# A change to a kernel

A Trainium2 kernel in raw Bass. Each change is traced through the code before it is run; then its result is given, and at the end why.

## The inputs

The reference program's inputs, by name, type and shape:

~~~text
x: float32 [4, 512, 256]
ctx_1024: float32 [4, 512, 256]
fside_Bx16xSxS2_0: float32 [4, 16, 512, 512]
fside_SxS2_0: float32 [512, 512]
mask_Bx1xSxS2_ik1: int32 [4, 1, 512, 512]
mask_BxS2_bf0: bool [4, 512]
L0_xattn_Wq: float32 [256, 256]
L0_xattn_Wk: float32 [256, 256]
L0_xattn_Wv: float32 [256, 256]
L0_xattn_Wo: float32 [256, 256]
L0_ffn_Wq: float32 [256, 256]
L0_ffn_bq: float32 [256]
L0_ffn_Wk: float32 [256, 256]
L0_ffn_bk: float32 [256]
L0_ffn_Wv: float32 [256, 256]
L0_ffn_bv: float32 [256]
L0_ffn_Wo: float32 [256, 256]
L0_ffn_bo: float32 [256]
L0_ffn_router_w: float32 [256, 1]
L0_ffn_router_b: float32 [1]
L0_ffn_W1: float32 [4, 256, 1024]
L0_ffn_b1: float32 [4, 1024]
L0_ffn_W2: float32 [4, 1024, 256]
L0_ffn_b2: float32 [4, 256]
L0_ffn_ln1_g: float32 [256]
L0_ffn_ln1_b: float32 [256]
L0_ffn_ln2_g: float32 [256]
L0_ffn_ln2_b: float32 [256]
L1_xattn_Wq: float32 [256, 256]
L1_xattn_bq: float32 [256]
L1_xattn_Wk: float32 [256, 256]
L1_xattn_bk: float32 [256]
L1_xattn_Wv: float32 [256, 256]
L1_xattn_bv: float32 [256]
L1_xattn_Wo: float32 [256, 256]
L1_xattn_bo: float32 [256]
L1_ffn_gate_w: float32 [256, 16]
L1_ffn_gate_b: float32 [16]
L1_ffn_ew1: float32 [16, 256, 512]
L1_ffn_ew3: float32 [16, 256, 512]
L1_ffn_ew2: float32 [16, 512, 256]
L1_ffn_sw1: float32 [2, 256, 512]
L1_ffn_sw3: float32 [2, 256, 512]
L1_ffn_sw2: float32 [2, 512, 256]
~~~

## The kernel

This version passes the check below. Parts that the changes do not touch are left out, as marked.

~~~python
from contextlib import ExitStack
import concourse.bass as bass
from concourse import mybir
from concourse.alu_op_type import AluOpType as ALU
F32 = mybir.dt.float32
F32R = mybir.dt.float32r
BF16 = mybir.dt.bfloat16
I32 = mybir.dt.int32
U32 = mybir.dt.uint32
ACT = mybir.ActivationFunctionType
AX = mybir.AxisListType.X
P = 128
B, S, D, H = 4, 512, 256, 16
# ... lines 14 to 16 left out
NT = N // P
ST = S // P
# ... lines 19 to 47 left out
def steps(eng, step, trips, behind=2, body=4):
# ... lines 49 to 58 left out
def need(eng, sem, value):
    if not isinstance(value, int) or value > 0:
        eng.wait_ge(sem, value)
# ... lines 62 to 68 left out
        self.eng, self.sem, self.base, self.k, self.loop, self.rate = eng, sem, 0, 0, None, 0
# ... lines 70 to 83 left out
class Program:
    def __init__(self, nc, t, out):
        self.nc, self.t, self.out, self.ctx = nc, t, out, ExitStack()
        self.n_sem, self.used = 0, []
    def sem(self, name, ctx=None):
        self.n_sem += 1
        self.used.append(self.nc.alloc_semaphore(f"{name}_{self.n_sem}"))
        return self.used[-1]
# ... lines 92 to 113 left out
        def _(eng):
            for b in range(B):
                eng.dma_start(self.x[:, b * ST:(b + 1) * ST, :], self.t["x"][b].rearrange("(t p) d -> p t d", p=P)).then_inc(s_x[b], 16)
        @block.gpsimd
        def _(eng):
            eng.memset(self.ident[:], 0.0).then_inc(s_c, 1)
            eng.wait_ge(s_c, 1)
            eng.affine_select(out=self.ident[:], in_=self.ident[:], compare_op=ALU.not_equal, fill=1.0,
                              base=0, pattern=[[-1, P]], channel_multiplier=1).then_inc(s_c, 1)
            eng.memset(self.zeros[:], 0.0)
        @block.vector
        def _(eng):
            eng.memset(self.q[AUX:AUX + 1].bitcast(F32), 1.0)
            eng.memset(self.k[AUX:AUX + 1].bitcast(F32), -1e-9)
# ... lines 128 to 130 left out
    def normalise(self, block, chain_sem, s_mv, s_rs, s_z, dst, src, ctx, gain=None, shift=None, before=None, ready=None):
# ... lines 132 to 135 left out
        def _(eng):
# ... lines 137 to 149 left out
            for b in range(B):
                rows = range(b * ST, (b + 1) * ST)
                if gain is None:
                    for n in rows:
                        chain(eng.tensor_scalar(dst[:, n, :], src[:, n, :], mv[:, n, 0:1], rs[:, n:n + 1],
                                                ALU.subtract, ALU.mult))
                else:
                    if b == 0:
                        ready(eng)
                    for n in rows:
                        chain(eng.scalar_tensor_tensor(out=dst[:, n, :], in0=src[:, n, :], scalar=mv[:, n, 0:1], in1=gain[:],
                                                       op0=ALU.subtract, op1=ALU.mult))
                    chain.wait()
                    for n in rows:
                        chain(eng.scalar_tensor_tensor(out=dst[:, n, :], in0=dst[:, n, :], scalar=rs[:, n:n + 1], in1=shift[:],
                                                       op0=ALU.mult, op1=ALU.add))
# ... lines 166 to 172 left out
    def norm_and_transpose(self, block, ctx, bank, banks, src, nat, featT, before=None):
        s_ch, s_mv, s_rs, s_z, s_tr, s_ev = (self.sem(n, ctx) for n in ("s_ch", "s_mv", "s_rs", "s_z", "s_tr", "s_ev"))
        rs = self.normalise(block, s_ch, s_mv, s_rs, s_z, nat, src, ctx, before=before)
        def tensor(eng, tenant_gone=None):
# ... lines 177 to 187 left out
        def _(eng):
            self.deviations(eng, s_mv, s_rs, rs)
# ... lines 190 to 195 left out
    def project(self, src, nat, qT, kvT, context, wq, wk, wv, bq, bk, bv, q_scale, QS, KS, VS, VW, mask=None, common=None, first=False, ring=None):
        nc = self.nc
        with ExitStack() as ctx:
# ... lines 199 to 229 left out
            with nc.Block() as block:
# ... lines 231 to 311 left out
                def _(eng):
# ... lines 313 to 321 left out
                    for n, (x, c, m) in enumerate(jobs):
                        eng.wait_ge(s_p, n + 1)
                        need(eng, s_lo, n - 1)
                        eng.tensor_scalar(whole[:, n % 2, :], pj[:, n % 4, :], bias[:, x, m:m + 1], q_scale if x == 0 else 1.0,
                                          ALU.add, ALU.mult).then_inc(s_t, 1)
# ... lines 327 to 336 left out
                        if common is not None and n % ST == ST - 1:
# ... lines 338 to 340 left out
                            eng.tensor_scalar(low[:, b], pad[:, b], 3.0e38, 10.0, ALU.mult, ALU.mult).then_inc(s_low, 1)
                            eng.wait_ge(s_low, b + 1)
                            eng.scalar_tensor_tensor(out=com[:, b], in0=am[:], scalar=-0.5,
                                                     in1=low[:, b].unsqueeze(1).to_broadcast([P, ST, S]), op0=ALU.mult, op1=ALU.add)\
                               .then_inc(s_com, 1)
                @block.scalar
                def _(eng):
                    for n in range(len(jobs)):
                        if n == n_first:
                            take(eng)
                        eng.wait_ge(s_t, n + 1)
                        need(eng, s_st[n % 4], stored[n % 4][n])
                        eng.copy(hi[:, n % 4, :], rows_of(n)).then_inc(s_hi, 1)
                @block.gpsimd
                def _(eng):
                    eng.memset(V[:, :, :, DK:VW], 1.0).then_inc(s_pad, 1)
                    if ring is not None:
                        rq, rk = ring
                        eng.wait_ge(s_pad, 1)
                        eng.memset(rq[AUX:SHIFT].bitcast(F32), 0.0).then_inc(s_pad, 1)
                        eng.wait_ge(s_pad, 2)
                        eng.memset(rk[AUX:SHIFT].bitcast(F32), 0.0).then_inc(s_pad, 1)
                        eng.wait_ge(s_pad, 3)
                        eng.memset(rk[SHIFT:SHIFT + 1].bitcast(F32), -1.0)
# ... lines 365 to 392 left out
    def finish_group(self, eng, pB, rec, O, g, s_b, s_r, s_n):
# ... lines 394 to 398 left out
        eng.tensor_tensor(O[:, b * ST:(b + 1) * ST, h * DK:(h + GROUP) * DK].rearrange("p t (h d) -> p t h d", d=DK),
                          o[:, :, :, 0:DK], rec[:].to_broadcast([P, ST, GROUP, DK]), ALU.mult).then_inc(s_n, 1)
    def attention_turned(self, QS, KS, VS, VW, O, mask=None, common=None, side=None):
        nc = self.nc
        with ExitStack() as ctx:
# ... lines 404 to 422 left out
            names = ("s_s", "s_x", "s_nm", "s_pad", "s_p", "s_t", "s_ea", "s_ed", "s_o", "s_oc", "s_b", "s_r", "s_n", "s_m")
            s_s, s_x, s_nm, s_pad, s_p, s_t, s_ea, s_ed, s_o, s_oc, s_b, s_r, s_n, s_m = (self.sem(n, ctx) for n in names)
# ... lines 425 to 432 left out
            with nc.Block() as block:
                @block.sync
                def _(eng):
# ... lines 436 to 453 left out
                    for i in range(NBH):
                        if i % 2 == 1 and i + 3 < NBH:
                            pair = (i + 3) // 2
                            need(eng, s_s, 8 * (pair - 1))
# ... lines 458 to 469 left out
                def _(eng):
                    if not per_group:
                        for i in range(NBH):
                            slot, turn = bias_of(i)
                            b = i // H
                            if i % H == 0:
                                eng.wait_ge(s_c[b % 2], 16 * (b // 2 + 1))
                            eng.wait_ge(s_f[slot], 16 * (turn + 1))
                            eng.tensor_tensor(M[:, slot], C[:, b % 2], M[:, slot], ALU.subtract).then_inc(s_m, 1)
                @block.tensor
                def _(eng):
                    def scores(i, qt):
# ... lines 482 to 490 left out
                        eng.matmul(pS[:, qt % 2, :], of, by, start=True, stop=True).then_inc(s_s, 1)
# ... lines 492 to 531 left out
                def _(eng):
# ... lines 533 to 536 left out
                    for i in range(NBH + BEHIND + GROUP):
                        if i < NBH:
# ... lines 539 to 545 left out
                            for qt in range(ST):
                                eng.wait_ge(s_s, 4 * i + qt + 1)
                                eng.tensor_tensor_reduce(X[:, i % 3, qt, :], pS[:, qt % 2, :], M[:, slot, qt, :],
                                                         2.0 if mask is None else 1.0, HIGHEST if mask is None else LOWEST,
                                                         ALU.add if mask is None else ALU.mult, ALU.min if mask is None else ALU.max,
                                                         mx[:, i % 3, qt:qt + 1]).then_inc(s_x, 1)
                            if mask is not None:
                                eng.wait_ge(s_x, 4 * (i + 1))
                                eng.tensor_scalar(nm[:, i % 3, :], mx[:, i % 3, :], -1.0, None, ALU.mult).then_inc(s_nm, 1)
# ... lines 555 to 591 left out
    def attention_direct(self, QS, KS, VS, VW, O, ring):
        nc = self.nc
        LAG = 6
        with ExitStack() as ctx:
# ... lines 596 to 607 left out
            names = ("s_s", "s_x", "s_pad", "s_nt", "s_nc", "s_t", "s_e", "s_o", "s_oc", "s_b", "s_r", "s_n")
            s_s, s_x, s_pad, s_nt, s_nc, s_t, s_e, s_o, s_oc, s_b, s_r, s_n = (self.sem(n, ctx) for n in names)
# ... lines 610 to 612 left out
            with nc.Block() as block:
# ... lines 614 to 640 left out
                def _(eng):
                    def scores(i, qt):
# ... lines 643 to 647 left out
                        eng.matmul(pS[:, qt % 2, :], q[0:AUX + 1, slot, j, qt * P:(qt + 1) * P], k[0:AUX + 1, slot, j, :],
                                   start=True, stop=True).then_inc(s_s, 1)
# ... lines 650 to 695 left out
                def _(eng):
                    eng.memset(pO[:], 0.0).then_inc(s_pad, 1)
                    for i in range(LAST):
                        if i < NBH:
                            pair, j = divmod(i, 2)
                            if j == 0:
                                need(eng, s_nt, pair - 1)
                            for qt in range(ST):
                                eng.wait_ge(s_s, 4 * i + qt + 1)
                                eng.tensor_reduce(nm[:, pair % 2, j * ST + qt:j * ST + qt + 1], pS[:, qt % 2, :], AX, ALU.min).then_inc(s_x, 1)
                        g, kt = divmod(i - LAG - GROUP, GROUP)
                        if kt == 1 and 0 < g <= NG:
                            self.finish_group(eng, pB, rec, O, g - 1, s_b, s_r, s_n)
# ... lines 709 to 731 left out
    def output(self, O, wo, bo, base, dst):
        nc = self.nc
        with ExitStack() as ctx:
# ... lines 735 to 738 left out
            py = self.ps("py", [P, 4, 512], ctx)
            s_w, s_tr, s_ev, s_y, s_a, s_b = (self.sem(n, ctx) for n in ("s_w", "s_tr", "s_ev", "s_y", "s_a", "s_b"))
            with nc.Block() as block:
                @block.sync
                def _(eng):
                    eng.dma_start(w[:], wo.rearrange("(k p) n -> p k n", p=P)).then_inc(s_w, 16)
                    if bo is not None:
                        eng.dma_start(brow[:], bo.partition_broadcast(P)).then_inc(s_w, 16)
                @block.tensor
                def _(eng):
# ... lines 749 to 758 left out
                    for b in range(B):
# ... lines 760 to 762 left out
                        for j in range(ST):
                            n = b * ST + j
                            need(eng, s_a, n - 3)
# ... lines 766 to 768 left out
                            ins.then_inc(s_y, 1)
                @block.scalar
                def _(eng):
                    for n in range(B * KD):
                        b, k = divmod(n, KD)
                        eng.wait_ge(s_tr, n + 1)
                        need(eng, s_y, (b - 1) * ST)
                        eng.copy(OT[:, b % 2, k, :], bank[:, n % 4, :]).then_inc(s_ev, 1)
                @block.vector
                def _(eng):
                    if bo is not None:
                        eng.wait_ge(s_w, 32)
                        for b in range(B):
                            rows = slice(b * ST, (b + 1) * ST)
                            eng.tensor_tensor(dst[:, rows, :], base[:, rows, :], brow[:].unsqueeze(1).to_broadcast([P, ST, D]),
                                              ALU.add).then_inc(s_b, 1)
                        eng.wait_ge(s_b, B)
                    src = base if bo is None else dst
                    for n in range(NT):
                        eng.wait_ge(s_y, n + 1)
                        eng.tensor_tensor(dst[:, n, :], src[:, n, :], py[:, n % 4, 0:D], ALU.add).then_inc(s_a, 1)
    def route_top1(self, src, xx, gain, shift, slot, tile_expert, XS):
        nc, t = self.nc, self.t
        with ExitStack() as ctx:
# ... lines 793 to 811 left out
            s_ch2, s_id = self.sem("s_ch2", ctx), self.sem("s_id", ctx)
            with nc.Block() as block:
                @block.sync
                def _(eng):
                    for dst, srcd in ((grow, gain), (brow, shift), (rb, t["L0_ffn_router_b"])):
                        eng.dma_start(dst[:], srcd.partition_broadcast(P)).then_inc(s_w, 16)
                    eng.dma_start(rw[:], t["L0_ffn_router_w"].rearrange("d o -> (d o)").partition_broadcast(P)).then_inc(s_w, 16)
                    eng.wait_ge(s_id, 3)
                    eng.dma_start(XS.rearrange("(p r) d -> p r d", p=P), blank[:]).then_inc(s_zero, 16)
# ... lines 821 to 823 left out
                def _(eng):
                    self.deviations(eng, s_mv, s_rs, rs)
                @block.vector
                def _(eng):
# ... lines 828 to 832 left out
                    for n in range(NT):
                        do(eng.tensor_tensor_reduce(junk[:, n, :], xx[:, n, 0:D], rw[:], 1.0, 0.0, ALU.mult, ALU.add, key[:, n:n + 1]))
# ... lines 835 to 864 left out
                    then(eng.tensor_tensor(w[:], w[:], oh[:], ALU.mult))
# ... lines 866 to 877 left out
                def _(eng):
                    eng.wait_ge(s_c, 5)
                    eng.wait_ge(s_oh, 1)
                    rhs = ohb[:].rearrange("p e n -> p (e n)")
                    eng.matmul(ps[:, 0, 0:E0 * NT], tri[:], rhs, start=True, stop=True)
                    eng.matmul(ps[:, 1, 0:E0 * NT], ones[:], rhs, start=True, stop=True).then_inc(s_p, 1)
                @block.gpsimd
                def _(eng):
                    eng.iota(xx[:, :, D:ROW].bitcast(I32), pattern=[[P, NT], [0, 1]], base=0, channel_multiplier=1).then_inc(s_id, 1)
                    eng.memset(blank[:, :, 0:D], 0.0).then_inc(s_id, 1)
                    eng.iota(blank[:, :, D:ROW].bitcast(I32), pattern=[[1, L0_SLOTS // P], [0, 1]], base=N,
                             channel_multiplier=L0_SLOTS // P).then_inc(s_id, 1)
# ... lines 890 to 902 left out
    def top1_tiles(self, tile_expert, XS, YS):
        nc, t = self.nc, self.t
        MF = FF0 // P
        with ExitStack() as ctx:
# ... lines 907 to 916 left out
            py = self.ps("py", [P, 2, 512], ctx)
            s_x, s_xt, s_h, s_hv, s_ha, s_y, s_yb = (self.sem(n, ctx) for n in ("s_x", "s_xt", "s_h", "s_hv", "s_ha", "s_y", "s_yb"))
# ... lines 919 to 921 left out
            with nc.Block() as block:
                @block.sync
                def _(eng):
                    def step(at):
                        i, u, par = at.i, at.half, at.odd
                        if inside(i, L0_TILES):
                            need(eng, s_y, i - 3)
# ... lines 929 to 941 left out
                def _(eng):
                    def step(at):
                        i, par = at.i, at.odd
                        a = at.back(1)
                        if inside(a.i, L0_TILES):
                            eng.wait_ge(s_h, a.i * 2 + 1)
                            need(eng, s_y, a.i - 1)
                            for m in range(MF // 2):
                                ins = eng.activation(hT[:, a.odd, m, :], ph[:, a.odd * 2, m * P:(m + 1) * P], ACT.Relu, bias=b1[:, a.slot, m:m + 1])
                            ins.then_inc(s_ha, 1)
                        if inside(i, L0_TILES):
                            eng.wait_ge(s_x, i + 1)
                            need(eng, s_h, (i - 1) * 2)
                            eng.copy(xT[:, par].rearrange("p k n -> p (k n)"), px[:, par, 0:KD * P]).then_inc(s_xt, 1)
                    steps(eng, step, L0_TILES, behind=1)
                @block.gpsimd
                def _(eng):
                    for i in range(L0_TILES):
                        eng.wait_ge(s_yb, i + 1)
                        eng.indirect_dma_start(out=YS, out_offset=bass.IndirectOffsetOnAxis(ap=xs[:, i % 4, D:ROW].bitcast(U32), axis=0),
                                               in_=ys[:, i % 2, :], in_offset=None).then_inc(s_st[i % 2], 16)
                    for s in s_st:
                        eng.wait_ge(s, 16 * L0_TILES // 2)
                @block.vector
                def _(eng):
                    def step(at):
                        i, par = at.i, at.odd
                        a = i - 1
                        if inside(a, L0_TILES):
                            eng.wait_ge(s_y, a + 1)
# ... lines 972 to 974 left out
                        if inside(i, L0_TILES):
                            eng.wait_ge(s_h, i * 2 + 2)
                            need(eng, s_y, i - 1)
# ... lines 978 to 984 left out
                def _(eng):
# ... lines 986 to 994 left out
                    def step(at):
# ... lines 996 to 1000 left out
                        if inside(b.i, L0_TILES):
# ... lines 1002 to 1007 left out
                            ins.then_inc(s_y, 1)
# ... lines 1009 to 1017 left out
    def combine_top1(self, xx, YS, gain, shift, x):
        nc = self.nc
        with ExitStack() as ctx:
# ... lines 1021 to 1023 left out
            s_g = [self.sem("s_g", ctx) for _ in range(B)]
            with nc.Block() as block:
                @block.sync
                def _(eng):
                    for b in range(B):
                        eng.dma_start(y[:, b * ST:(b + 1) * ST, :], YS[b * S:(b + 1) * S].rearrange("(t p) d -> p t d", p=P)).then_inc(s_g[b], 16)
                    eng.dma_start(grow[:], gain.partition_broadcast(P)).then_inc(s_w, 16)
                    eng.dma_start(brow[:], shift.partition_broadcast(P)).then_inc(s_w, 16)
                def before(eng, chain, b):
                    eng.wait_ge(s_g[b], 16)
# ... lines 1034 to 1039 left out
                def _(eng):
                    self.deviations(eng, s_mv, s_rs, rs)
                @block.vector
                def _(eng):
                    eng.wait_ge(s_z, B)
                    eng.tensor_tensor(x[:], x[:], y[:], ALU.add)
# ... lines 1046 to 1052 left out
                def _(eng):
                    take_rows(eng)
# ... lines 1055 to 1058 left out
                def _(eng):
                    def between():
                        if counts:
                            counts.pop(0)(eng)
                    turn_rows(eng)
                    eng.wait_ge(s_zT, KD * B)
                    choose(eng)
                    shared(eng, range(0, 1), lambda: None)
                    counts[:0] = [lambda eng: None] * 3 + [turn]
                    shared(eng, range(1, B), between)
                    while counts:
                        between()
    def top2_gate(self, block, ctx, pt, zT, w_k, oh, lgG, asG):
# ... lines 1072 to 1086 left out
        def _(eng):
            eng.dma_start(gw[:], t["L1_ffn_gate_w"].rearrange("(k p) e -> p k e", p=P)).then_inc(s_w, 16)
            eng.dma_start(gb[:], t["L1_ffn_gate_b"].partition_broadcast(P)).then_inc(s_w, 16)
        @block.gpsimd
        def _(eng):
            eng.iota(rev[:], pattern=[[-1, E1]], base=E1, channel_multiplier=0,
                     allow_small_or_imprecise_dtypes=True).then_inc(s_c, 1)
# ... lines 1094 to 1107 left out
        def _(eng):
            eng.wait_ge(s_d, 1)
            eng.activation(sc[:], tmp[:], ACT.Exp).then_inc(s_e, 1)
        @block.vector
        def _(eng):
# ... lines 1113 to 1125 left out
            then(eng.tensor_tensor(sc[:], sc[:], per_token(m), ALU.mult))
            then(eng.tensor_tensor(sc[:], sc[:], per_expert(gb), ALU.add))
            for k in range(TOPK):
                then(eng.tensor_reduce(m[:], sc[:], AX, ALU.max))
                then(eng.tensor_tensor(tmp[:], sc[:], per_token(m), ALU.is_equal))
                then(eng.tensor_tensor(tmp[:], tmp[:], per_expert(rev), ALU.mult))
                then(eng.tensor_reduce(m[:], tmp[:], AX, ALU.max))
                then(eng.tensor_tensor(oh[:, k], per_expert(rev), per_token(m), ALU.is_equal))
                then(eng.tensor_tensor(tmp[:], oh[:, k], lg[:], ALU.mult))
                then(eng.tensor_reduce(w_k[:, k, :], tmp[:], AX, ALU.add))
                if k + 1 < TOPK:
                    then(eng.scalar_tensor_tensor(out=sc[:], in0=oh[:, k], scalar=LOWEST, in1=sc[:], op0=ALU.mult, op1=ALU.add))
# ... lines 1138 to 1149 left out
    def top2_capacity(self, block, ctx, pt, lgG, asG, oh, scatter):
# ... lines 1151 to 1158 left out
        before = self.sb("before", [P, P], ctx=ctx)
# ... lines 1160 to 1166 left out
        def _(eng):
            do = Chain(eng, s_c)
            do(eng.iota(own[:], pattern=[[N, TOPK], [P, NT]], base=DROP_ROW, channel_multiplier=1,
                        allow_small_or_imprecise_dtypes=True))
            do(eng.iota(e_of[:], pattern=[[0, 1]], base=0, channel_multiplier=1))
            do(eng.memset(before[:], 0.0))
            def near(a, groups):
                do.wait()
                do(eng.affine_select(out=a[:], in_=a[:], compare_op=ALU.not_equal, fill=1.0, base=groups * E1,
                                     pattern=[[-1, P]], channel_multiplier=1))
            for groups in range(1, P // E1):
                near(before, groups)
            do.wait()
            do(eng.tensor_copy(same[:], before[:]))
            for groups in range(0, -(P // E1), -1):
                near(same, groups)
            self.n_setup = do.value()
# ... lines 1184 to 1197 left out
        def _(eng):
# ... lines 1199 to 1205 left out
                eng.wait_ge(s_r, asked + 1 + (0 if i is None else i))
            def count(src, than, op, i=None):
                add(eng.tensor_scalar(t0[:], src[:], than, 0.0, op, ALU.add, accum_out=cnt[:]), i)
            def search(src):
                then(eng.memset(cand[:], 32768.0))
                then(eng.memset(bit[:], 32768.0))
                with eng.Fori(0, BITS) as i:
                    do.enter(i, 3)
                    count(src, cand[:, 0:1], ALU.is_ge, i)
                    then(eng.tensor_scalar(gain[:], total, want[:, 0:1], 0.5, ALU.is_ge, ALU.subtract))
                    then(eng.scalar_tensor_tensor(out=cand[:], in0=gain[:], scalar=bit[:, 0:1], in1=cand[:], op0=ALU.mult, op1=ALU.add))
                    then(eng.tensor_scalar(bit[:], bit[:], 0.5, None, ALU.mult))
                    do.leave(BITS)
                then(eng.tensor_scalar(thr[:], cand[:], -0.5, None, ALU.add))
            bits = lgG[:].rearrange("p h t -> p (h t)").bitcast(I32)
            chosen = asG[:].rearrange("p h t -> p (h t)")
            then(eng.tensor_scalar(flip[:], bits, 31, None, ALU.arith_shift_right))
            then(eng.tensor_scalar(flip[:], flip[:], -2147483648, None, ALU.bitwise_or))
            then(eng.tensor_tensor(flip[:], flip[:], bits, ALU.bitwise_xor))
            then(eng.tensor_scalar(t0[:].bitcast(I32), flip[:], 16, 0xffff, ALU.logical_shift_right, ALU.bitwise_and))
            then(eng.tensor_copy(hi[:], t0[:].bitcast(I32)))
            then(eng.tensor_scalar(t1[:].bitcast(I32), flip[:], 0xffff, None, ALU.bitwise_and))
            then(eng.tensor_copy(lo[:], t1[:].bitcast(I32)))
            then(eng.scalar_tensor_tensor(out=hi[:], in0=hi[:], scalar=1.0, in1=chosen, op0=ALU.add, op1=ALU.mult))
            then(eng.tensor_scalar(hi[:], hi[:], -1.0, None, ALU.add))
            then(eng.memset(want[:], float(CAP)))
            eng.wait_ge(s_c, self.n_setup)
            then(eng.tensor_scalar(e_of[:], e_of[:], E1 - 1, None, ALU.bitwise_and))
            then(eng.tensor_copy(first[:], e_of[:]))
            then(eng.tensor_scalar(first[:], first[:], float(CAP), -1.0, ALU.mult, ALU.add))
            search(hi)
            asked += BITS
            count(hi, thr[:, 0:1], ALU.is_gt)
            asked += 1
            then(eng.tensor_tensor(want[:], want[:], total, ALU.subtract))
            then(eng.tensor_scalar(t1[:], hi[:], thr[:, 0:1], None, ALU.is_equal))
            then(eng.scalar_tensor_tensor(out=lo[:], in0=lo[:], scalar=1.0, in1=t1[:], op0=ALU.add, op1=ALU.mult))
            then(eng.tensor_scalar(lo[:], lo[:], -1.0, None, ALU.add))
            then(eng.tensor_copy(hi[:], t0[:]))
            search(lo)
            asked += BITS
            count(lo, thr[:, 0:1], ALU.is_gt)
            asked += 1
            then(eng.tensor_tensor(want[:], want[:], total, ALU.subtract))
            then(eng.tensor_tensor(hi[:], hi[:], t0[:], ALU.add))
            add(eng.tensor_scalar(lo[:], lo[:], thr[:, 0:1], 0.0, ALU.is_equal, ALU.add, accum_out=cnt[:]))
            asked += 1
            then(eng.tensor_copy(off[:], total))
            zeros = self.zeros[:, 0:2 * P]
            then(eng.tensor_tensor_scan(t1[:], lo[:], zeros, off[:, 0:1], ALU.add, ALU.add))
            then(eng.tensor_scalar(t1[:], t1[:], want[:, 0:1], None, ALU.is_le))
            then(eng.tensor_tensor(t1[:], t1[:], lo[:], ALU.mult))
            then(eng.tensor_tensor(t0[:], hi[:], t1[:], ALU.add))
            add(eng.tensor_reduce(cnt[:], t0[:], AX, ALU.add))
            then(eng.tensor_tensor(off[:], first[:], total, ALU.add))
            then(eng.tensor_tensor_scan(t1[:], t0[:], zeros, off[:, 0:1], ALU.add, ALU.add))
            eng.sem_inc(s_k, 1)
            eng.wait_ge(s_t, 1)
            for x, dst in enumerate((pos, kept)):
                for h in range(2):
                    do(eng.tensor_copy(dst[:].rearrange("p (g h) e -> p h g e", h=2)[:, h],
                                       pt[:, x, h * P:(h + 1) * P].rearrange("p (g e) -> p g e", e=E1)))
            do.wait()
            for k in range(TOPK):
                then(eng.tensor_tensor(tmp[:], oh[:, k], pos[:], ALU.mult))
                then(eng.tensor_reduce(pk[:, k, :], tmp[:], AX, ALU.add))
                then(eng.tensor_tensor(tmp[:], oh[:, k], kept[:], ALU.mult))
                then(eng.tensor_reduce(kk[:, k, :], tmp[:], AX, ALU.add))
            then(eng.tensor_tensor(idx[:], pk[:], own[:], ALU.subtract))
            then(eng.tensor_tensor(idx[:], idx[:], kk[:], ALU.mult))
            then(eng.tensor_tensor(idx[:], idx[:], own[:], ALU.add))
            then(eng.tensor_copy(scatter[:], idx[:]))
            eng.sem_inc(s_ix, 1)
        return parts, s_ix
    def shared(self, block, ctx, z, zT, out, scatter, s_ix, XS, YS):
        t = self.t
        MF = FSH // P
        w1, w3 = (self.sb(n, [P, KD, FSH], ctx=ctx) for n in ("w1", "w3"))
        w2 = self.sb("w2", [P, MF, D], ctx=ctx)
        act, p3c = (self.sb(n, [P, 2, S], ctx=ctx) for n in ("act", "p3c"))
# ... lines 1286 to 1292 stand in the diff
            for w, src in ((w1, t["L1_ffn_sw1"]), (w3, t["L1_ffn_sw3"])):
                for k in range(KD):
                    eng.dma_start(w[:, k].rearrange("p (s f) -> p s f", s=NSH),
                                  src[:, k * P:(k + 1) * P, :].rearrange("s p f -> p s f")).then_inc(s_w, 16)
            eng.dma_start(w2[:], t["L1_ffn_sw2"].rearrange("s (m p) d -> p (s m) d", p=P)).then_inc(s_w, 16)
            eng.wait_ge(s_id, 3)
            eng.dma_start(XS[0:L1_SLOTS].rearrange("(p r) d -> p r d", p=P), blank[:]).then_inc(s_zero, 16)
# ... lines 1300 to 1310 stand in the diff
                                     start=(m == 0), stop=(m == MF - 1))
                    if m == MF // 2:
                        between()
                ins.then_inc(s_y, 1)
                between()
        def tensor(eng, batches, between):
            for c in batches:
                if c == 0:
                    eng.wait_ge(s_w, 80)
                for m in range(MF):
                    q = c * MF + m
                    need(eng, s_a, (q - 1) * 2)
                    for w, bank in ((w1, p1), (w3, p3)):
                        for k in range(KD):
                            ins = eng.matmul(bank[:, q % 2, :], w[:, k, m * P:(m + 1) * P], zT[:, k, c * S:(c + 1) * S],
                                             start=(k == 0), stop=(k == KD - 1))
                        if w is w1:
                            between()
                    ins.then_inc(s_h, 1)
                    between()
                if c:
                    down(eng, c - 1, between)
                if c == B - 1:
                    down(eng, c, between)
        @block.scalar
        def _(eng):
            def take(c):
                for j in range(ST):
                    n = c * ST + j
                    eng.wait_ge(s_y, n + 1)
                    eng.copy(out[:, n, :], py[:, n % 2, 0:D]).then_inc(s_x, 1)
            for c in range(B):
# ... lines 1343 to 1349 stand in the diff
                    take(c - 1)
            take(B - 1)
        def dispatch(eng, k, n):
            if k == 0 and n == 0:
                eng.wait_ge(s_ix, 1)
                eng.wait_ge(s_zero, 32)
            eng.indirect_dma_start(out=XS, out_offset=bass.IndirectOffsetOnAxis(ap=scatter[:, k, n:n + 1], axis=0),
                                   in_=z[:, n, :], in_offset=None).then_inc(s_s, 16)
        @block.gpsimd
        def _(eng):
            eng.iota(z[:, :, D:ROW].bitcast(I32), pattern=[[P, NT], [0, 1]], base=0, channel_multiplier=1).then_inc(s_id, 1)
# ... lines 1361 to 1375 stand in the diff
            eng.wait_ge(s_id2, 1)
# ... lines 1377 to 1382 stand in the diff
        MF = FF1 // P
        NTL = len(CAP_TILES)
        with ExitStack() as ctx:
            w1, w3 = (self.sb(n, [P, 4, KD, FF1], ctx=ctx) for n in ("w1", "w3"))
            w2 = self.sb("w2", [P, 4, MF, D], ctx=ctx)
            xs = self.sb("xs", [P, 4, NTL, ROW], ctx=ctx)
            xT = self.sb("xT", [P, 2, KD, CAP], ctx=ctx)
            act = self.sb("act", [P, 2, CAP], ctx=ctx)
            g = self.sb("g", [P, 2, MF, CAP], ctx=ctx)
            ys = self.sb("ys", [P, 2, NTL, D], ctx=ctx)
            px = self.ps("px", [P, KD, 512], ctx)
            p1 = self.ps("p1", [P, 2, 512], ctx)
            p3 = self.ps("p3", [P, 2, 512], ctx)
            py = self.ps("py", [P, 2, 512], ctx)
            s_x, s_xt, s_h, s_a, s_g, s_y, s_yb = (self.sem(n, ctx) for n in ("s_x", "s_xt", "s_h", "s_a", "s_g", "s_y", "s_yb"))
            s_w = [self.sem("s_w", ctx) for _ in range(4)]
            s_st = [self.sem("s_st", ctx) for _ in range(2)]
            LOADS = (3 + NTL) * 16
            with nc.Block() as block:
                @block.sync
                def _(eng):
                    def step(at):
                        i, u, par = at.i, at.half, at.odd
                        if not inside(i, E1):
                            return
                        need(eng, s_y, (i - 3) * NTL)
                        if i >= 4:
                            eng.wait_ge(s_st[at.odd], (at.half - 1) * 16 * NTL)
                        one = bass.ds(i, 1)
                        for w, src in ((w1, "L1_ffn_ew1"), (w3, "L1_ffn_ew3"), (w2, "L1_ffn_ew2")):
                            eng.dma_start(w[:, at.slot], t[src][one].rearrange("o (k p) f -> p (o k) f", p=P)).then_inc(s_w[at.slot], 16)
                        for j, (s, rows) in enumerate(CAP_TILES):
                            eng.dma_start(xs[0:rows, at.slot, j, :], XS[bass.ds(i * CAP + s, rows), :]).then_inc(s_w[at.slot], 16)
                    for i in range(E1):
                        step(Step(i, i // 2, i % 2, i // 4, i % 4))
                @block.tensor
                def _(eng):
                    def up(at, m):
                        i = at.i
                        need(eng, s_g, i * MF + m - 1)
                        for w, bank in ((w1, p1), (w3, p3)):
                            for k in range(KD):
                                ins = eng.matmul(bank[:, m % 2, 0:CAP], w[:, at.slot, k, m * P:(m + 1) * P], xT[:, at.odd, k, :],
                                                 start=(k == 0), stop=(k == KD - 1))
                        ins.then_inc(s_h, 1)
                    def step(at):
                        i = at.i
                        a, b = at.back(1), at.back(2)
                        if inside(a.i, E1):
                            eng.wait_ge(s_xt, (a.i + 1) * KD)
                            up(a, 0)
                        if inside(b.i, E1):
                            eng.wait_ge(s_g, (b.i + 1) * MF)
                            for j, (s, rows) in enumerate(CAP_TILES):
                                need(eng, s_yb, b.i * NTL + j - 1)
                                for m in range(MF):
                                    ins = eng.matmul(py[0:rows, (b.odd + j) % 2, 0:D], g[:, b.odd, m, s:s + rows], w2[:, b.slot, m, :],
                                                     start=(m == 0), stop=(m == MF - 1))
                                ins.then_inc(s_y, 1)
                        if inside(a.i, E1):
                            for m in range(1, MF - 1):
                                up(a, m)
                        if inside(i, E1):
                            eng.wait_ge(s_w[at.slot], (at.quarter + 1) * LOADS)
                            need(eng, s_xt, i * KD)
                            for k in range(KD):
                                for j, (s, rows) in enumerate(CAP_TILES):
                                    ins = eng.transpose(px[:, k, s:s + rows], xs[0:rows, at.slot, j, k * P:(k + 1) * P],
                                                        self.ident[0:rows, 0:rows])
                                ins.then_inc(s_x, 1)
                        if inside(a.i, E1):
                            up(a, MF - 1)
                    steps(eng, step, E1)
                @block.scalar
                def _(eng):
                    def gate(a, m):
                        if inside(a.i, E1):
                            eng.wait_ge(s_h, a.i * MF + m + 1)
                            need(eng, s_g, a.i * MF + m - 1)
                            eng.activation(act[:, m % 2, :], p1[:, m % 2, 0:CAP], ACT.Silu).then_inc(s_a, 1)
# ... lines 1463 to 1476 left out
                def _(eng):
                    for i in range(E1):
                        for j, (s, rows) in enumerate(CAP_TILES):
                            eng.wait_ge(s_yb, i * NTL + j + 1)
                            eng.indirect_dma_start(out=YS, out_offset=bass.IndirectOffsetOnAxis(ap=xs[0:rows, i % 4, j, D:ROW].bitcast(U32), axis=0),
                                                   in_=ys[0:rows, i % 2, j, :], in_offset=None).then_inc(s_st[i % 2], 16)
                    for s in s_st:
                        eng.wait_ge(s, 16 * NTL * E1 // 2)
                @block.vector
                def _(eng):
                    def gated(i, par, m):
                        eng.wait_ge(s_a, i * MF + m + 1)
                        if m == 0:
                            need(eng, s_y, (i - 1) * NTL)
                        eng.tensor_tensor(g[:, par, m, :], act[:, m % 2, :], p3[:, m % 2, 0:CAP], ALU.mult).then_inc(s_g, 1)
                    def step(at):
# ... lines 1493 to 1496 left out
                        if inside(a, E1):
                            if not isinstance(a, int) or a >= 2:
                                eng.wait_ge(s_st[1 - par], (at.half if par else at.half - 1) * 16 * NTL)
                            for j, (s, rows) in enumerate(CAP_TILES):
                                eng.wait_ge(s_y, a * NTL + j + 1)
# ... lines 1502 to 1506 left out
    def combine_top2(self, w_k, YS, common, x):
        nc = self.nc
        with ExitStack() as ctx:
            y = self.sb("y", [P, NT, TOPK, D], ctx=ctx)
            s_g, s_ch = [self.sem("s_g", ctx) for _ in range(4)], self.sem("s_ch", ctx)
            s_b, s_o = self.sem("s_b", ctx), self.sem("s_o", ctx)
            with nc.Block() as block:
                @block.sync
                def _(eng):
                    for b in range(B):
                        for k in range(TOPK):
                            rows = slice(k * N + b * S, k * N + (b + 1) * S)
                            eng.dma_start(y[:, b * ST:(b + 1) * ST, k, :], YS[rows].rearrange("(t p) d -> p t d", p=P)).then_inc(s_g[b], 16)
                    for b in range(B):
                        eng.wait_ge(s_b, b + 1)
                        eng.dma_start(self.out[b].rearrange("(t p) d -> p t d", p=P), x[:, b * ST:(b + 1) * ST, :]).then_inc(s_o, 16)
                    eng.wait_ge(s_o, 16 * B)
                @block.vector
                def _(eng):
                    do = Chain(eng, s_ch)
                    do(eng.scalar_tensor_tensor(out=x[:], in0=common[:], scalar=1.0 / NSH, in1=x[:], op0=ALU.mult, op1=ALU.add))
                    do.wait()
                    for b in range(B):
                        eng.wait_ge(s_g[b], 16 * TOPK)
                        for k in range(TOPK):
                            for n in range(b * ST, (b + 1) * ST):
                                do(eng.scalar_tensor_tensor(out=x[:, n, :], in0=y[:, n, k, :], scalar=w_k[:, k, n:n + 1], in1=x[:, n, :],
                                                            op0=ALU.mult, op1=ALU.add))
                            do.wait()
                        eng.sem_inc(s_b, 1)
# ... lines 1537 to 1624 left out
~~~

## The check

Each version is built for the chip and then run in the instruction-level simulator with its race detector on. The run must end, and the outputs must be finite and agree with the reference within bounds. A version can fail by a data race, a semaphore race, a deadlock, NaN or inf, wrong values, a read of memory that it has not written, or a refusal by the build. The simulator fills memory that was never written with NaN and refuses most reads of bytes that still belong to an earlier tile. The race detector takes semaphore waits and drains, with what follows from them, as order. Queue order serves between TensorE's matmuls and transposes, except in the row-tile case below; on another engine it does not order a compute instruction's write after an earlier compute instruction's read, whatever the distance. It also counts as data races, when nothing orders them, two engines on one PSUM bank and 32-partition quadrant, reads included; two matmuls from different row tiles of one tiling mode into one bank and quadrant; and two Pool instructions in which different Q7 cores both read or both write the same 16 partitions, the cores being counted from each operand's start partition. A wait on an engine's compute instruction covers its earlier compute instructions. Most reads of SBUF or PSUM bytes last written under another tensor's name are refused, padding included.

## Change 1, to the kernel above

~~~diff
--- before.py
+++ after.py
@@ -1286,7 +1286,7 @@
         g = self.sb("g", [P, 2, MF, S], ctx=ctx)
         p1, p3, py = (self.ps(n, [P, 2, 512], ctx) for n in ("p1", "p3", "py"))
         s_w, s_h, s_a, s_g, s_y, s_x, s_zero = (self.sem(n, ctx) for n in ("s_w", "s_h", "s_a", "s_g", "s_y", "s_x", "s_zero"))
-        s_s, s_id, s_id2 = (self.sem(n, ctx) for n in ("s_s", "s_id", "s_id2"))
+        s_s, s_id, s_id2, s_last = (self.sem(n, ctx) for n in ("s_s", "s_id", "s_id2", "s_last"))
         blank = self.sb("blank", [P, L1_SLOTS // P, ROW], ctx=ctx)
         @block.sync
         def _(eng):
@@ -1300,11 +1300,16 @@
             eng.dma_start(YS[0:TOPK * N].rearrange("(p r) d -> p r d", p=P),
                           self.zeros[:, 0:D].unsqueeze(1).to_broadcast([P, TOPK * N // P, D])).then_inc(s_zero, 16)
             eng.wait_ge(s_zero, 32)
+        def multiplied(eng, n):
+            if n <= MF * (B - 1):
+                need(eng, s_g, n)
+            else:
+                eng.wait_ge(s_last, n - MF * (B - 1))
         def down(eng, c, between):
             for j in range(ST):
                 n = c * ST + j
                 if j == 0:
-                    eng.wait_ge(s_g, (c + 1) * MF)
+                    multiplied(eng, (c + 1) * MF)
                 need(eng, s_x, n - 1)
                 for m in range(MF):
                     ins = eng.matmul(py[:, n % 2, 0:D], g[:, c % 2, m, j * P:(j + 1) * P], w2[:, m, :],
@@ -1343,7 +1348,7 @@
                 for m in range(MF):
                     q = c * MF + m
                     eng.wait_ge(s_h, q + 1)
-                    need(eng, s_g, q - 1)
+                    multiplied(eng, q - 1)
                     eng.activation(act[:, q % 2, :], p1[:, q % 2, :], ACT.Silu).then_inc(s_a, 1)
                     eng.copy(p3c[:, q % 2, :], p3[:, q % 2, :]).then_inc(s_a, 1)
                 if c:
@@ -1361,15 +1366,13 @@
             eng.memset(blank[:, :, 0:D], 0.0).then_inc(s_id, 1)
             eng.iota(blank[:, :, D:ROW].bitcast(I32), pattern=[[1, L1_SLOTS // P], [0, 1]], base=TOPK * N,
                      channel_multiplier=L1_SLOTS // P).then_inc(s_id, 1)
-            for c in range(B):
+            for c in range(B - 1):
                 for m in range(MF):
                     q = c * MF + m
                     eng.wait_ge(s_a, (q + 1) * 2)
                     need(eng, s_y, (c - 1) * ST)
                     eng.tensor_tensor(g[:, c % 2, m, :], act[:, q % 2, :], p3c[:, q % 2, :], ALU.mult).then_inc(s_g, 1)
-                    if c == B - 1:
-                        dispatch(eng, 0, m)
-            for n in range(MF, NT):
+            for n in range(NT):
                 dispatch(eng, 0, n)
             eng.wait_ge(s_s, 16 * NT)
             eng.iota(z[:, :, D:ROW].bitcast(I32), pattern=[[P, NT], [0, 1]], base=N, channel_multiplier=1).then_inc(s_id2, 1)
@@ -1377,6 +1380,14 @@
             for n in range(NT):
                 dispatch(eng, 1, n)
             eng.wait_ge(s_s, 16 * NT * TOPK)
+        @block.vector
+        def _(eng):
+            c = B - 1
+            for m in range(MF):
+                q = c * MF + m
+                eng.wait_ge(s_a, (q + 1) * 2)
+                need(eng, s_y, (c - 1) * ST)
+                eng.tensor_tensor(g[:, c % 2, m, :], act[:, q % 2, :], p3c[:, q % 2, :], ALU.mult).then_inc(s_last, 1)
         return tensor
     def experts(self, XS, YS):
         nc, t = self.nc, self.t
~~~

### Trace

1. The hunks, in order.
   - Hunk 1 adds the semaphore `s_last`.
   - Hunk 2 adds `multiplied(eng, n)`, which waits on `s_g` up to `MF * (B - 1)` and on `s_last` beyond that. `down` calls it before reading `g`.
   - Hunk 3 makes the Scalar queue call it before overwriting `act` and `p3c`.
   - Hunk 4 cuts the Pool products to batches 0 to 2 and moves all sixteen first-choice dispatches after them.
   - Hunk 5 gives the Vector queue the products of batch 3: it reads `act` and `p3c`, writes `g[:, 1]` and increments `s_last`.

2. Counts of the split semaphore. Pool increments `s_g` once for each q from 0 to 3·MF−1, ending at 3·MF. Vector increments `s_last` once per m, ending at MF.
   - In `down`, c = 0, 1 and 2 ask for `s_g` at MF, 2·MF and 3·MF; the last satisfies `n <= MF * (B - 1)`.
   - c = 3 asks for 4·MF, which becomes `s_last` at MF.
   - On Scalar, q = 0 and 1 ask for −1 and 0, and `need` emits nothing.
   - q = 3·MF+1 asks for `s_g` at 3·MF, and q = 3·MF+2 for `s_last` at 1. The final q = 4·MF−1 asks for MF−2.

   Every value is reached, and each semaphore has one incrementing engine.

3. Reuse of `act` and `p3c`: can Scalar overwrite a slot that either multiplying engine still reads? At q it overwrites the slot of q−2.
   - For q = 3·MF the reader is Pool's product 3·MF−2, covered by `s_g` at 3·MF−1.
   - For q = 3·MF+1 it is Pool's last product, covered by 3·MF.
   - For q = 3·MF+2 it is Vector's first, covered by `s_last` at 1.

   In the other direction Vector waits `s_a` at `(q + 1) * 2`, after both Scalar writes for q. The slots are ordered both ways at the change of engine.

4. Reuse of `g[:, 1]`. Batch 1 was written by Pool and read by `down(1)`. Vector now writes batch 3 there after `need(eng, s_y, (c - 1) * ST)`, which is `s_y` at 8.
   - The eighth `s_y` increment is on the last matmul of `down(1)`, n = 7, so every read of batch 1 is covered. TensorE matmuls complete in program order, as the Trainium skill's TensorE page states.
   - `down(1)` itself waited for `s_g` at 2·MF, so Pool's older writes are ordered before Vector's through that chain.
   - `down(3)` waits for all MF Vector writes before its first read.

   Both write-after-write and read-after-write close.

5. Legality of the new Vector instruction. `act`, `p3c` and `g` are all made by `self.sb` with 128 partitions, so both inputs start at partition 0 and quadrants match. A two-input `tensor_tensor` from SBUF is an ordinary Vector operation, and the expert code uses it for a `g` product. Pool and Vector sharing SBUF ports costs time, not correctness. No PSUM operand is involved. `s_last` adds no tile.

6. Does Vector's place in its own queue produce a cycle? `shared` receives `s_ix`, which `top2_capacity` returns, so its Vector body is registered after the capacity body. Products of batch 3 therefore begin only once capacity finishes, and capacity needs its counts from TensorE. TensorE issues those through `between` while running `shared(eng, range(1, B), between)`. Could TensorE block on batch 3 before the counts are all issued?

   Without `s_last`, Scalar can finish q = 3·MF and 3·MF+1. TensorE at q waits `s_a` at `(q - 1) * 2`, so it reaches q = 3·MF+3 inclusive. For MF of at least 4, calls to `between` by then are:
   - two batches at 2·MF, plus two `down` calls at 8 each;
   - four rows of batch 3 at two calls, giving 8.

   That totals 4·MF + 24. For MF = 8 it is 56. For MF = 4 it is 40, plus two rows of `down(2)` (n = 8 and 9; n = 10 waits for `s_x` at 9, which comes from `take(2)`), giving 44.

7. How many calls are needed? The search begins at 32768, halves `bit` each trip and subtracts 0.5 at the end. The last move must be 0.5, so BITS is 16. The printed capacity code asks for 16 + 1 + 16 + 1 + 1 + 1 = 36 totals, then one turn awaited by `s_t`. With three empty entries and `turn` in front this is about 41, if each list entry is one request. Both 44 and 56 suffice. The values of `FSH` and the entries of `parts` are left out, so this margin is not proved.

8. A comparison bounds step 7. Before the change, Pool made product 3·MF and then met `dispatch(eng, 0, 0)`, which waits for `s_ix`. Products from 3·MF+1 on thus already depended on capacity finishing. The change withholds one further product, moving TensorE's stopping point back by one row, two `between` calls where MF is at least 5. A cycle would need a list falling exactly in that gap.

9. Vector bodies registered after `shared`: could one be needed earlier? The tensor body calls names returned by the gate, capacity and shared helpers, and no later Vector body is printed in this block. `take_rows` precedes the left-out lines 1055 to 1058. Were it on Vector and behind the helpers, the gate's Vector body would already wait for `zT` that nothing had evacuated. Nothing printed places needed work behind the new products.

10. Dispatches. The first still waits `s_ix` and `s_zero` at 32; the sync queue reached the latter after `s_id` at 3, covering the row ids in `z`. All sixteen complete before the second iota, through `eng.wait_ge(s_s, 16 * NT)`. `s_id2` and the second round stand unchanged. No dispatch reads `g`, `act` or `p3c`, so their new place alters no data. Pool no longer holds products behind DMA issue, and no Vector wait depends on a dispatch.

11. Weighing. Counts, slot reuse and engine legality close. The riskiest new access is Vector's write of `g[:, 1]`, closed by `need(eng, s_y, (c - 1) * ST)` with `s_y` at 8. The residual doubt is a deadlock through the counts interleaved on TensorE; the estimate leaves room and the previous dependency was nearly the same. The forecast is a pass.

Verdict before the run: it passes the check (chance of passing: 86 in 100).

### Result

The version passed the check. It also gave the right result on a Trainium2 chip.

## Why change 1 passed

A near version failed with a semaphore race:

~~~text
SemaphoreRace: Activation (I-15704) waits for semaphore $182 s_g_448 >= 24, which can be met by Pool (I-15806) (incremented it to 24) and also by DVE (I-15913) (incremented it to 25): on hardware the wait may pass after either.
~~~

From that version to this one:

~~~diff
--- before.py
+++ after.py
@@ -1287,5 +1287,5 @@
         p1, p3, py = (self.ps(n, [P, 2, 512], ctx) for n in ("p1", "p3", "py"))
         s_w, s_h, s_a, s_g, s_y, s_x, s_zero = (self.sem(n, ctx) for n in ("s_w", "s_h", "s_a", "s_g", "s_y", "s_x", "s_zero"))
-        s_s, s_id, s_id2 = (self.sem(n, ctx) for n in ("s_s", "s_id", "s_id2"))
+        s_s, s_id, s_id2, s_last = (self.sem(n, ctx) for n in ("s_s", "s_id", "s_id2", "s_last"))
         blank = self.sb("blank", [P, L1_SLOTS // P, ROW], ctx=ctx)
         @block.sync
@@ -1301,9 +1301,14 @@
                           self.zeros[:, 0:D].unsqueeze(1).to_broadcast([P, TOPK * N // P, D])).then_inc(s_zero, 16)
             eng.wait_ge(s_zero, 32)
+        def multiplied(eng, n):
+            if n <= MF * (B - 1):
+                need(eng, s_g, n)
+            else:
+                eng.wait_ge(s_last, n - MF * (B - 1))
         def down(eng, c, between):
             for j in range(ST):
                 n = c * ST + j
                 if j == 0:
-                    eng.wait_ge(s_g, (c + 1) * MF)
+                    multiplied(eng, (c + 1) * MF)
                 need(eng, s_x, n - 1)
                 for m in range(MF):
@@ -1344,5 +1349,5 @@
                     q = c * MF + m
                     eng.wait_ge(s_h, q + 1)
-                    need(eng, s_g, q - 1)
+                    multiplied(eng, q - 1)
                     eng.activation(act[:, q % 2, :], p1[:, q % 2, :], ACT.Silu).then_inc(s_a, 1)
                     eng.copy(p3c[:, q % 2, :], p3[:, q % 2, :]).then_inc(s_a, 1)
@@ -1383,5 +1388,5 @@
                 eng.wait_ge(s_a, (q + 1) * 2)
                 need(eng, s_y, (c - 1) * ST)
-                eng.tensor_tensor(g[:, c % 2, m, :], act[:, q % 2, :], p3c[:, q % 2, :], ALU.mult).then_inc(s_g, 1)
+                eng.tensor_tensor(g[:, c % 2, m, :], act[:, q % 2, :], p3c[:, q % 2, :], ALU.mult).then_inc(s_last, 1)
         return tensor
     def experts(self, XS, YS):
~~~

The riskiest place is where the multiplying engine changes. Scalar at q overwrites the `act` and `p3c` slot of q−2, so its wait must prove that one particular product has finished. `multiplied(eng, q - 1)` with `.then_inc(s_last, 1)` keeps this right: Pool alone raises `s_g` and Vector alone raises `s_last`.

In the near version both engines raised `s_g`. Its message names Activation waiting for 24, met by Pool's increment to 24 or DVE's to 25. The ordered count puts Pool's total at 24, which is 3·MF, so MF is 8 and the wait is likely Scalar's at q = 25.

Vector's product 24 waits only for `s_a` at 50 and `s_y` at 8; nothing orders it after Pool's product 23. Twenty-three Pool increments and one from DVE also make 24. Scalar could then overwrite slot 1 while Pool still reads it, and by the same count `down(2)` could read `g` before product 23 lands (both not run).

The deciding rule comes from the message: a wait that another engine's increment can meet does not prove the intended one. The passing kernel before the change had Pool alone raise `s_g`. The changed version passed the simulator and gave the right result on a chip.

The trace in hindsight. Steps 2 and 3 decided it: one incrementing engine per semaphore, and both sides of the change of engine ordered.

Step 1 is false in "moves all sixteen first-choice dispatches": with MF = 8, eight move; `for n in range(MF, NT)` already stood after the loop. Step 5 is false in "the expert code uses it for a `g` product": that product reads `p3` from `self.ps`, so one input is PSUM.

The recount for MF = 8 gives 32 + 16 + 8 = 56 calls against about 41 needed. Steps 7 and 9 rested on left-out lines (`parts`, `take_rows`); the result settles the deadlock doubt for the version run, and the near message's 24 fixes MF.

To carry over. When part of a loop moves to a second engine, check whether that engine's increments can satisfy a count meant to prove the first engine's last products. If nothing orders the two engines, a shared total below the sum of both engines' increments does not show which product finished.
